# A change to a kernel

A Trainium2 kernel in raw Bass. Each change is traced through the code before it is run; then its result is given, and at the end why.

## The inputs

From the reference program:

~~~python
kernel_name = 'mk_prb_d1_jaxref_r4_a417ac'
_drawn_inputs = setup_inputs
def setup_inputs(seed: int=0):
    np.random.seed(seed)
    _w = jnp.asarray
    def _L0_attn_setup():
        import jax, jax.numpy as jnp
        import numpy as np
        D_MODEL = 256
        N_HEAD = 16
        HEAD_DIM = D_MODEL // N_HEAD
        key = jax.random.key(seed)
        k1, k2, k3 = jax.random.split(key, 3)
        x = jax.random.normal(k1, (2, 512, D_MODEL), dtype=jnp.float32)
        w_in = jax.random.normal(k2, (3 * D_MODEL, D_MODEL), dtype=jnp.float32) * (1.0 / np.sqrt(D_MODEL))
        w_out = jax.random.normal(k3, (D_MODEL, D_MODEL), dtype=jnp.float32) * (1.0 / np.sqrt(D_MODEL))
        return {'x': x, 'w_in': w_in, 'w_out': w_out}
    _L0_attn_in = _L0_attn_setup()
    def _L0_ffn_setup():
        import jax, jax.numpy as jnp
        import numpy as np
        DIM = 256
        def _reference_tuple_inner(x, W_r, W_k, W_v, mu_r, mu_k):
            B, T, C = x.shape
            x_prev = jnp.concatenate([jnp.zeros((B, 1, C), x.dtype), x[:, :-1, :]], axis=1)
            xr = mu_r * x + (1.0 - mu_r) * x_prev
            xk = mu_k * x + (1.0 - mu_k) * x_prev
            r = jax.nn.sigmoid(jnp.einsum('btc,dc->btd', xr, W_r))
            k = jnp.einsum('btc,dc->btd', xk, W_k)
            k_act = jnp.square(jax.nn.relu(k))
            out = r * jnp.einsum('btc,dc->btd', k_act, W_v)
            new_state = x[:, -1, :]
            return (out, new_state)
        key = jax.random.key(seed)
        ks = jax.random.split(key, 6)
        B, T, C = (8, 512, DIM)
        x = jax.random.normal(ks[0], (B, T, C), dtype=jnp.float32)
        s = 1.0 / np.sqrt(C)
        W_r = jax.random.uniform(ks[1], (C, C), jnp.float32, -s, s)
        W_k = jax.random.uniform(ks[2], (C, C), jnp.float32, -s, s)
        W_v = jax.random.uniform(ks[3], (C, C), jnp.float32, -s, s)
        mu_r = jax.random.uniform(ks[4], (C,), jnp.float32)
        mu_k = jax.random.uniform(ks[5], (C,), jnp.float32)
        return {'x': x, 'W_r': W_r, 'W_k': W_k, 'W_v': W_v, 'mu_r': mu_r, 'mu_k': mu_k}
    _L0_ffn_in = _L0_ffn_setup()
    _d = {'L0_attn_x': _L0_attn_in['x'], 'L0_attn_w_in': _L0_attn_in['w_in'], 'L0_attn_w_out': _L0_attn_in['w_out'], 'L0_ffn_W_r': _L0_ffn_in['W_r'], 'L0_ffn_W_k': _L0_ffn_in['W_k'], 'L0_ffn_W_v': _L0_ffn_in['W_v'], 'L0_ffn_mu_r': _L0_ffn_in['mu_r'], 'L0_ffn_mu_k': _L0_ffn_in['mu_k']}
    _x0 = _d['L0_attn_x']
    _d['L0_attn_x'] = jax.random.normal(jax.random.fold_in(jax.random.key(seed), 1), (2, 2048, 256), dtype=_x0.dtype)
    del _x0
    return _d
def setup_inputs(seed=0):
    import zlib
    import numpy as np
    out = dict(_drawn_inputs(seed))
    spreads = {}
    factors = {'L0_ffn_W_r': 3.308, 'L0_ffn_mu_r': 6.652}
    for name, (base, spread) in spreads.items():
        noise = np.random.default_rng([zlib.crc32(name.encode()), seed]).standard_normal(out[name].shape)
        drawn = base * np.exp(spread * noise) if base else spread * noise
        out[name] = jnp.asarray(drawn.astype(out[name].dtype))
    for name, factor in factors.items():
        out[name] = (out[name] * factor).astype(out[name].dtype)
    return out
~~~

## The kernel

This version passes the check below. Parts that the changes do not touch are left out, as marked.

~~~python
from contextlib import ExitStack
import concourse.bass as bass
from concourse import mybir
F32 = mybir.dt.float32
BF16 = mybir.dt.bfloat16
F32R = mybir.dt.float32r
ALU = mybir.AluOpType
ACT = mybir.ActivationFunctionType
AX_X = mybir.AxisListType.X
P = 128
B, T, C = 2, 2048, 256
H, HD = 16, 16
# ... lines 13 to 15 left out
CH = 512
NCH = T // CH
SUB = CH // P
NT = T // P
GH = 4
NG = H // GH
HW = 32
NEG = -1e30
LOWEST = -3e38
Q_PARTS = (0, 1, 0)
K_PARTS = (0, 0, 1)
ROWS = HD * len(Q_PARTS)
SHIFT_PARTS = 2
KROWS = ROWS + SHIFT_PARTS
HALF = 64
# ... lines 31 to 46 stand in the diff
KT0 = [SUB * u * (u + 1) // 2 for u in range(NCH + 1)]
KTILES = KT0[NCH]
SLOTS = KTILES * GH
OUT_AT = {**{(2, 8 + k): k for k in range(4)}, **{(3, k): 4 + k for k in range(16)}}
OUTS = B * NT
DIAGS = 8
# ... lines 53 to 55 left out
SRING = 3
MRING = 2
MBANKS = 2 * MRING
def piece(f):
    u = max(v for v in range(NCH) if PIECE0[v] <= f)
    js, pc = divmod(f - PIECE0[u], u + 1)
    j, s = divmod(js, SUB)
    return u, j, s, pc, (CH if pc < u else P * (s + 1))
def key_tiles(u):
    return SUB * (u + 1)
def first_query(u, kt):
# ... lines 67 to 79 stand in the diff
    return SPREAD[u, kt, half], KT0[u] + kt >= AHEAD_FROM
def score_uses(first, last):
    uses = []
    for u in range(NCH):
        for kt in range(key_tiles(u)):
            uses += [("scores", (KT0[u] + kt) * GH + at) for at in range(GH // 2)]
            if first and (u, kt) in FIRST_SV_AT:
# ... lines 87 to 98 stand in the diff
    def until(at):
        return HEAD_START * min(max(0, at - PIECES_FROM), PIECES_UNTIL - PIECES_FROM) // (PIECES_UNTIL - PIECES_FROM)
    return range(until(n * TOKEN_STEPS + step), until(n * TOKEN_STEPS + step + 1))
def build(nc, x, w_in_t, w_r_t, w_k_t, w_v_t, w_out_t, mu_rk, out):
    parts_d = nc.dram_tensor("parts_d", [2, 2 * B, C, T], F32, kind="Internal").ap()
    vpad_d = nc.dram_tensor("vpad_d", [B * NG, P, NT, GH * HW], F32, kind="Internal").ap()
    ffn_d = nc.dram_tensor("ffn_d", [B * T, C], F32, kind="Internal").ap()
    with ExitStack() as whole:
        ident = whole.enter_context(nc.sbuf_tensor("ident", [P, P], F32))
        w_out_sb = whole.enter_context(nc.sbuf_tensor("w_out_sb", [P, CC, C], F32))
        consts_ready = whole.enter_context(nc.semaphore("consts_ready"))
        ops = Operands(nc, whole, parts_d, vpad_d)
        stores = Stores(nc, whole)
        block = whole.enter_context(nc.Block())
        stage_tokens(nc, block, x, w_in_t, w_r_t, w_k_t, w_v_t, w_out_t, mu_rk,
                     parts_d, vpad_d, ffn_d, ident, w_out_sb, consts_ready, ops, stores)
        with ExitStack() as ctx:
            attn_t = ctx.enter_context(nc.sbuf_tensor("attn_t", [P, B * CC, T], F32))
            stage_attention(nc, block, ops, stores, ident, attn_t, ffn_d, w_out_sb, out)
class Stores:
# ... lines 119 to 121 left out
    def __init__(self, nc, ctx):
        def sem(name):
            return ctx.enter_context(nc.semaphore(name))
# ... lines 125 to 137 left out
class Operands:
    def __init__(self, nc, ctx, parts_d, vpad_d):
        def sb(name, shape, dt=F32):
            return ctx.enter_context(nc.sbuf_tensor(name, shape, dt))
        def sem(name):
            return ctx.enter_context(nc.semaphore(name))
        self.LOADS = len(Q_PARTS) * 2 * 16
        self.q_op = sb("q_op", [P, 2, GH // 2, T], F32R)
        self.k_op = sb("k_op", [P, 2, GH // 2, T], F32R)
        self.v_sb = sb("v_sb", [P, 2, NT, GH * HW])
        self.after = sb("after", [P, NT, GH, HD])
        self.v_after = sb("v_after", [P, 2, NT, GH * HW])
        self.keys_after = sb("keys_after", [P, P])
        self.ones = sb("ones", [P, P])
        self.mask16 = sb("mask16", [P, 2, P], BF16)
        self.pick16 = sb("pick16", [P, 2, P], BF16)
# ... lines 154 to 160 stand in the diff
        self.v_loaded = [sem("v_loaded0"), sem("v_loaded1")]
        self.piece_ready, self.piece_reduced = sem("piece_ready"), sem("piece_reduced")
        self.max_ready = sem("max_ready")
        self.hi_ready, self.shift_ready = sem("shift_hi_ready"), sem("shift_ready")
# ... lines 165 to 173 stand in the diff
        pool.memset(self.ones[:], 1.0).then_inc(self.consts_set, 1)
        pool.memset(self.mask16[:], 0.0).then_inc(self.consts_set, 1)
        pool.memset(self.pick16[:], 0.0).then_inc(self.consts_set, 1)
# ... lines 177 to 179 left out
        pool.affine_select(out=self.keys_after[:], in_=self.ones[:], compare_op=ALU.is_gt, fill=0.0, base=0,
                           pattern=[[-1, P]], channel_multiplier=1).then_inc(self.consts_made, 1)
        for e in range(2):
            rows = slice(e * HALF, (e + 1) * HALF)
            for half in range(2):
                pool.wait_ge(self.consts_made, 1 + 4 * e + 2 * half)
                mask, pick = self.mask16[rows, half], self.pick16[rows, half]
                pool.affine_select(out=mask, in_=mask, compare_op=ALU.is_ge, fill=NEG, base=half * HALF,
                                   pattern=[[-1, P]], channel_multiplier=1).then_inc(self.consts_made, 1)
                pool.wait_ge(self.consts_made, 2 + 4 * e + 2 * half)
                pool.affine_select(out=pick, in_=pick, compare_op=ALU.not_equal, fill=1.0, base=half * HALF,
# ... lines 191 to 195 left out
        for half in range(2):
            counts = self.v_after[:, half].rearrange("p t (h w) -> p t h w", w=HW)[:, :, :, HD:HW]
            pool.iota(counts, pattern=[[-P, NT], [0, GH], [0, HW - HD]], base=T - 1, channel_multiplier=-1,
                      allow_small_or_imprecise_dtypes=True).then_inc(self.consts_made, 1)
    def place_ones(self, sp):
        sp.wait_ge(self.consts_set, 5)
        for e in range(2):
            rows = self.k_op[e * HALF + ROWS:e * HALF + KROWS].rearrange("r p j (n w) -> r (p j n) w", w=P).bitcast(F32)
            sp.dma_start(rows, self.ones[0:SHIFT_PARTS].unsqueeze(1).broadcast_to([SHIFT_PARTS, GH * NT, P])).then_inc(self.ones_placed, 16)
    def load_scores(self, sp, i, p):
        for r in range(len(Q_PARTS)):
            for e in range(2):
                rows = slice(e * HALF + r * HD, e * HALF + (r + 1) * HD)
                sp.dma_start(self.q_op[rows, p].bitcast(F32),
                             self.parts_in[Q_PARTS[r], 0, i, p, e]).then_inc(self.q_loaded[p], 16)
                sp.dma_start(self.k_op[rows, p].bitcast(F32),
                             self.parts_in[K_PARTS[r], 1, i, p, e]).then_inc(self.k_loaded[p], 16)
    def load_chunk(self, sp, c):
        cols = slice(c * CH, (c + 1) * CH)
        for r in range(len(Q_PARTS)):
            for e in range(2):
                rows = slice(e * HALF + r * HD, e * HALF + (r + 1) * HD)
                sp.dma_start(self.q_op[rows, 0, :, cols].bitcast(F32),
                             self.parts_in[Q_PARTS[r], 0, 0, 0, e][:, :, cols]).then_inc(self.chunk_loaded[c], 16)
                sp.dma_start(self.k_op[rows, 0, :, cols].bitcast(F32),
                             self.parts_in[K_PARTS[r], 1, 0, 0, e][:, :, cols]).then_inc(self.chunk_loaded[c], 16)
    def loaded(self, p, groups):
# ... lines 223 to 233 stand in the diff
        pool.wait_ge(self.v_loaded[p], 16 * loads)
        values = self.v_sb[:, p].rearrange("p t (h w) -> p t h w", w=HW)
        for j in range(NT - 2, -1, -1):
# ... lines 237 to 239 left out
    def score_piece(self, pe, ps_m, ring, f, p, base):
        u, j, s, pc, width = piece(f)
        pe.wait_ge(self.piece_reduced, base + f + 1 + MRING - ring)
        q0 = u * CH + s * P
        for e in (1, 0):
            rows = slice(e * HALF, e * HALF + ROWS)
            last = pe.matmul(ps_m[:, f % ring * 2 + e, 0:width], self.q_op[rows, p, j, q0:q0 + P],
                             self.k_op[rows, p, j, pc * CH:pc * CH + width], start=True, stop=(pc < u))
        if pc == u:
            for k in range(2):
                for e in (1, 0):
                    half = slice(e * HALF, (e + 1) * HALF)
                    last = pe.matmul(ps_m[:, f % ring * 2 + e, s * P + k * HALF:width], self.pick16[half, k],
                                     self.mask16[half, k, k * HALF:P], start=False, stop=(k == 1))
        last.then_inc(self.piece_ready, 1)
    def reduce_piece(self, dve, ps_m, ring, f, base):
        u, j, s, pc, width = piece(f)
        dve.wait_ge(self.piece_ready, base + f + 1)
        bank = f % ring * 2
        both = self.part_max[:, u].rearrange("p (e j s) c -> p e j s c", j=GH // 2, s=SUB)[:, :, j, s, pc]
        dve.tensor_reduce(both, ps_m[:, bank:bank + 2, 0:width], AX_X, ALU.max).then_inc(self.piece_reduced, 1)
    def max_step(self, dve, k, u, n, reduced):
        by_head = [self.shift[:, u, :, part].rearrange("p s h -> p h s") for part in range(SHIFT_PARTS)]
        if k == 0:
            dve.wait_ge(self.piece_reduced, reduced + MRING)
            dve.tensor_reduce(self.row_max[:, u].rearrange("p h s -> p (h s)"), self.part_max[:, u, :, 0:u + 2], AX_X,
                              ALU.max).then_inc(self.max_ready, 1)
        if k == 1:
            dve.wait_ge(self.max_ready, n + 1)
            dve.tensor_scalar(by_head[0].bitcast(F32R), self.row_max[:, u], -1.0, None, ALU.mult).then_inc(self.hi_ready, 1)
        if k == 2:
# ... lines 271 to 276 stand in the diff
            if k == 0 and close:
                for step in range(MAX_STEPS):
                    self.max_step(dve, step, u, n0 + u, base + PIECE0[u + 1])
            elif 0 <= k < MAX_STEPS and not (u == NCH - 1 or close):
                self.max_step(dve, k, u, n0 + u, base + PIECE0[u + 1])
def stage_tokens(nc, block, x, w_in_t, w_r_t, w_k_t, w_v_t, w_out_t, mu_rk,
                 parts_d, vpad_d, ffn_d, ident, w_out_sb, consts_ready, ops, stores):
    with ExitStack() as ctx:
        def sb(name, shape, dt=F32):
            return ctx.enter_context(nc.sbuf_tensor(name, shape, dt))
        def ps(name, shape):
            return ctx.enter_context(nc.psum_tensor(name, shape, F32))
        def sem(name):
            return ctx.enter_context(nc.semaphore(name))
# ... lines 291 to 306 left out
        xn_t = sb("xn_t", [P, CC, CH + 1])
        mixed = sb("mixed", [P, 2, CC, CH])
        parts = sb("parts", [P, 2, 2, 2 * CC, CH])
        v_pad = sb("v_pad", [P, 2, SUB, H, HW])
        k_act = sb("k_act", [P, CC, CH])
# ... lines 312 to 315 left out
        ps_m = ps("ps_pieces", [P, 2, CH])
# ... lines 317 to 335 left out
        def _(sp):
# ... lines 337 to 339 left out
            def batch(b, last):
                for c in range(NCH):
# ... lines 342 to 364 left out
                    for part in range(2):
                        dst = parts_d[part].rearrange("(z b) (cc p) t -> b p z cc t", b=B, p=P)
                        for z in range(2):
                            sp.dma_start(dst[b, :, z, :, c * CH:(c + 1) * CH],
                                         parts[:, par, part, z * CC:(z + 1) * CC]).then_inc(parts_stored[par], 16)
# ... lines 370 to 385 left out
            sp.sem_inc(ops.piece_reduced, MRING)
            for half in range(2):
                sp.sem_inc(ops.shift_loaded[half], ops.SHIFTS)
# ... lines 389 to 391 left out
        def _(pool):
# ... lines 393 to 405 left out
            pool.memset(ident[:], 0.0).then_inc(setup_done, 1)
# ... lines 407 to 410 left out
            pool.memset(v_pad[:, :, :, :, HD:HW], 1.0).then_inc(setup_done, 1)
# ... lines 412 to 440 left out
        def _(dve):
# ... lines 442 to 502 left out
        def _(act):
# ... lines 504 to 506 left out
            def keep_tokens(n, first):
                act.wait_ge(xt_ready, n + 1)
                act.copy(xn_t[:, :, 0:1], zeros[:] if first else xn_t[:, :, CH:CH + 1]).then_inc(halo_ready, 1)
                act.wait_ge(halo_ready, n + 1)
                act.copy(xn_t[:, :, 1:CH + 1], ps_xt[:]).then_inc(xn_t_ready, 1)
            def high_part(n, par, j):
                act.wait_ge(qk_ready, n * 4 + j + 1)
                act.activation(parts[:, par, 0, j].bitcast(F32R), ps_qk[:, j % 2], ACT.Copy,
                               scale=SCALE if j < CC else 1.0).then_inc(hi_ready, 1)
            def keep_v(n, par, half):
# ... lines 517 to 525 stand in the diff
                    n = b * NCH + c
                    stores = b * 2 + c // 2
# ... lines 528 to 535 stand in the diff
                    high_part(n, par, 2)
                    high_part(n, par, 3)
                    if not (last and c == NCH - 1):
# ... lines 539 to 546 stand in the diff
                        act.activation(ffn[:, par, half * 2:half * 2 + 2], ps_vr[:, half], ACT.Sigmoid).then_inc(gate_ready, 1)
                    if not (last and c == NCH - 1):
                        keep_tokens(n + 1, c == NCH - 1)
# ... lines 550 to 555 left out
        def _(pe):
            def turn_tokens(n):
# ... lines 558 to 560 left out
                for cc in range(CC):
                    for s in range(SUB):
                        last = pe.transpose(ps_xt[:, cc, s * P:(s + 1) * P], xn[:, s, cc * P:(cc + 1) * P], ident[:])
                last.then_inc(xt_ready, 1)
            def project_qk(n, j):
# ... lines 566 to 569 left out
                for cc in range(CC):
                    last = pe.matmul(ps_qk[:, j % 2], w_in_sb[:, cc, j * P:(j + 1) * P],
                                     xn_t[:, cc, 1:CH + 1], start=(cc == 0), stop=(cc == CC - 1))
                last.then_inc(qk_ready, 1)
            def two_tiles(psum, half, lhs, weights):
                for s in range(2):
                    for cc in range(CC):
                        t = half * 2 + s
# ... lines 578 to 591 stand in the diff
                    some = pieces_beside_tokens(*at)
                    for f in some:
                        if f == 0:
# ... lines 595 to 605 stand in the diff
                    for j in range(2):
                        project_qk(n, j)
                        pieces(c, j)
                    for half in range(2):
                        pe.wait_ge(gate_ready, n * 2 + half + 1)
                        two_tiles(ps_vr[:, half], half, xn_t[:, :, 1:CH + 1], w_in_sb[:, :, 2 * C:3 * C]).then_inc(v_ready, 1)
# ... lines 612 to 642 left out
def stage_attention(nc, block, ops, stores, ident, attn_t, ffn_d, w_out_sb, out):
    with ExitStack() as ctx:
        def sb(name, shape, dt=F32):
            return ctx.enter_context(nc.sbuf_tensor(name, shape, dt))
        def ps(name, shape):
            return ctx.enter_context(nc.psum_tensor(name, shape, F32))
        def sem(name):
            return ctx.enter_context(nc.semaphore(name))
        probs = sb("probs", [P, PRING, CH])
        masked_weight = sb("masked_weight", [P, NCH, GH * SUB])
        diag_weight = sb("diag_weight", [P, 2, GH * SUB, P])
        sums = sb("sums", [P, 2, CH])
        turned = sb("turned", [P, CH])
        inv_denom = sb("inv_denom", [P, CH // HW])
        normed = sb("normed", [P, 2, CH])
        ps_s = ps("ps_s", [P, SRING, CH])
        ps_m = ps("ps_m", [P, MBANKS, CH])
        ps_o = ps("ps_o", [P, CH])
        weight_ready, diag_ready = sem("weight_ready"), sem("diag_ready")
        suffix_ready, v_after_ready = sem("suffix_ready"), sem("v_after_ready")
        scores_ready, probs_ready, probs_masked, probs_used = (
            sem("scores_ready"), sem("probs_ready"), sem("probs_masked"), sem("probs_used"))
# ... lines 665 to 670 left out
        y_ready, total_ready = sem("y_ready"), sem("total_ready")
        ffn_tiles = ffn_d.rearrange("(n s p) c -> n p s c", s=SUB, p=P)
        out_tiles = out.rearrange("(n s p) c -> n p s c", s=SUB, p=P)
        passed = sem("passed_mask")
# ... lines 675 to 682 stand in the diff
                 for buf in (v_sb, v_after) for half in range(ORING // 2)]
        def unit_of(i, p, u):
            return (i * 2 + p) * NCH + u
# ... lines 686 to 688 left out
        def _(sp):
            def keep_normed(i, p, u):
                sp.wait_ge(normed_ready, unit_of(i, p, u) + 3)
                for h in range(GH):
                    row = (p * GH + h) * HD
                    sp.dma_start(attn_t[row:row + HD, i, u * CH:(u + 1) * CH],
                                 normed[h * HW:h * HW + HD, u % 2]).then_inc(normed_stored[u % 2], 16)
# ... lines 696 to 698 left out
            def group(i, p, first=False, last=False):
# ... lines 700 to 705 left out
                ops.place_shift(sp, p, 2, unit_of(i, p, 2))
                if not last:
                    sp.wait_ge(masked_done, unit_of(i, p, 0) + 1)
                    sp.wait_ge(probs_used, weighed_to(unit_of(i, p, 0)))
# ... lines 710 to 712 left out
                ops.place_shift(sp, p, 3, unit_of(i, p, 3))
# ... lines 714 to 716 left out
                if not last:
                    ops.place_shift(sp, 1 - p, 0, unit_of(i, p, NCH))
# ... lines 719 to 726 left out
            sp.sem_inc(probs_ready, SRING)
# ... lines 728 to 738 left out
            for s in normed_stored:
                sp.wait_ge(s, STORES * (1 + B * NG * NCH // 2))
# ... lines 741 to 743 left out
        def _(pool):
            def spread_weight(u, n):
# ... lines 746 to 748 left out
                for d in range(DIAGS):
                    some = slice(d * GH * SUB // DIAGS, (d + 1) * GH * SUB // DIAGS)
# ... lines 751 to 757 left out
            def group(i, p, first=False, last=False):
                G = i * 2 + p
                for u in range(NCH):
                    if u == 2 and not last:
                        pool.wait_ge(v_after_ready, G * 4 + 4)
                        ops.add_up_after(pool, 1 - p, G + 1, i + 1 + p)
                    if last and u == 1:
                        pool.wait_ge(masked_done, unit_of(i, p, 0) + 1)
                        pool.wait_ge(probs_used, weighed_to(unit_of(i, p, 0)))
# ... lines 767 to 771 left out
                    if u == NCH - 1 and not last:
                        spread_weight(0, unit_of(i, p, NCH))
                    for kt in range(SUB * u, SUB * u + SUB):
                        for h in range(GH):
                            slot = (KT0[u] + kt) * GH + h
                            pool.wait_ge(probs_ready, G * SLOTS + slot + 1 + SRING)
                            pool.sem_inc(passed, 1)
                            blk = probs[:, slot % PRING, 0:P]
# ... lines 780 to 783 left out
                    if u < NCH - 1:
                        spread_weight(u + 1, unit_of(i, p, u + 1))
# ... lines 786 to 794 left out
        def _(act):
            def weight(n, u):
                act.wait_ge(max_ready, n + 1)
                act.activation(masked_weight[:, u], row_max[:, u].rearrange("p h s -> p (h s)"), ACT.Exp,
                               scale=-1.0).then_inc(weight_ready, 1)
            def keep_suffix(p, quad, n, bank):
# ... lines 801 to 810 stand in the diff
                act.wait_ge(normed_ready, n + 1)
                act.copy(sums[:, par], ps_o[:]).then_inc(sums_ready, 1)
            def group(i, p, first=False, last=False):
                G = i * 2 + p
                for u in range(NCH):
                    nxt = NCH if u == NCH - 1 else 0
                    for kt in range(key_tiles(u)):
                        width = CH - first_query(u, kt)
                        act.wait_ge(probs_used, G * KTILES + KT0[u] + kt + 1)
                        for h in range(GH):
# ... lines 821 to 840 stand in the diff
                    keep_sums(unit_of(i, p, NCH - 1), 1)
            stores.parts_and_values(act)
            for u in range(2):
                weight(u, u)
# ... lines 845 to 850 left out
        def _(dve):
            def norm_step(k, n, par, stored):
                blocks = turned[:].rearrange("p (b w) -> p b w", w=HW)
                if k == 0:
                    if n == 0:
                        stores.ffn(dve)
                    dve.wait_ge(normed_ready, n + 2)
                    dve.wait_ge(sums_ready, n + 2)
                    dve.transpose(turned[:], sums[:, par]).then_inc(turned_ready, 1)
                if k == 1:
                    dve.wait_ge(turned_ready, n + 1)
                    dve.reciprocal(inv_denom[:], blocks[:, :, HD]).then_inc(denom_ready, 1)
                if k == 2:
                    dve.wait_ge(denom_ready, n + 1)
                    dve.tensor_tensor(blocks[:, :, 0:HD], blocks[:, :, 0:HD],
                                      inv_denom[:].unsqueeze(2).broadcast_to([P, CH // HW, HD]), ALU.mult).then_inc(divided, 1)
                if k == 3:
                    dve.wait_ge(divided, n + 1)
                    dve.wait_ge(normed_stored[par], (stored + 1) * STORES)
                    dve.transpose(normed[:, par], turned[:]).then_inc(normed_ready, 1)
            def add_tile(k):
                n, t = divmod(k, SUB)
                dve.wait_ge(ffn_loaded[n % ORING], 16 * (n // ORING + 1))
                dve.wait_ge(y_ready, k + 1)
                dve.tensor_tensor(total[n % ORING][:, t], total[n % ORING][:, t], ps_m[:, k % MBANKS, 0:C],
                                  ALU.add).then_inc(total_ready, 1)
            def group(i, p, first=False, last=False):
                G = i * 2 + p
                for u in range(NCH):
                    for hs in range(key_tiles(u) * GH):
                        some, ahead = pieces_at(u, hs // GH, hs % GH // 2)
                        if hs % 2 == 0 and not (ahead and last):
                            base = (G + ahead) * PIECES
# ... lines 884 to 893 stand in the diff
                    for k in range(NORM_STEPS):
                        norm_step(k, unit_of(i, p, NCH - 1), 1, G * (NCH // 2) + (NCH - 1) // 2)
                    for k in range(len(OUT_AT), OUTS):
# ... lines 897 to 903 left out
        def _(pe):
            def wait_for_bank(what, which, i, p, first, last):
                uses = score_uses(first, last)
                G = i * 2 + p
                at = uses.index((what, which)) - SRING
                if at < 0:
                    if not first:
                        pe.wait_ge(probs_ready, G * SLOTS + at + 1 + SRING)
                elif uses[at][0] == "scores":
# ... lines 913 to 928 stand in the diff
                values = v_sb[:, p, tiles].rearrange("p s (h w) -> p (s h) w", w=HW)[:, :, 0:HD]
                width = SUB * GH * HD
                pe.matmul(ps_s[:, bank, 0:width], keys_after[:], values, start=True, stop=False)
                pe.matmul(ps_s[:, bank, 0:width], ones[:], after[:, tiles].rearrange("p s h d -> p (s h d)"),
                          start=False, stop=True).then_inc(suffix_ready, 1)
            def score_tile(u, kt, at, i, p, first, last):
                slot = (KT0[u] + kt) * GH + at
                h = HEAD_AT[at]
# ... lines 937 to 943 stand in the diff
                if kt == 0:
                    pe.wait_ge(sums_ready, n + 1)
                if kt < SUB * u:
                    pe.wait_ge(probs_ready, G * SLOTS + (KT0[u] + kt + 1) * GH + SRING)
                else:
                    pe.wait_ge(probs_masked, n * (SUB * GH) + (kt - SUB * u + 1) * GH)
                q0 = first_query(u, kt)
                for at, h in enumerate(HEAD_AT):
                    last = pe.matmul(ps_o[h * HW:(h + 1) * HW, q0:CH], v_sb[:, p, kt, h * HW:(h + 1) * HW],
                                     probs[:, ((KT0[u] + kt) * GH + at) % PRING, 0:CH - q0],
                                     start=(kt == 0), stop=(kt == key_tiles(u) - 1))
                last.then_inc(probs_used, 1)
            def masked_keys(p, u, G):
                pe.wait_ge(diag_ready, (G * NCH + u + 1) * DIAGS)
                pe.wait_ge(v_after_ready, G * 4 + 4)
                for s in range(SUB):
                    for h in range(GH):
                        last = pe.matmul(ps_o[h * HW:(h + 1) * HW, s * P:(s + 1) * P],
                                         v_after[:, p, u * SUB + s, h * HW:(h + 1) * HW],
                                         diag_weight[:, u % 2, h * SUB + s], start=False, stop=False)
                last.then_inc(masked_done, 1)
            def finish_unit(p, u, G, step):
                weigh_values(p, u, key_tiles(u) - LAG + step, G)
            def output_tile(k):
                n, t = divmod(k, SUB)
                b, c = divmod(n, NCH)
                if k < MBANKS:
                    pe.wait_ge(ops.piece_reduced, B * NG * PIECES + MRING)
                else:
                    pe.wait_ge(total_ready, k + 1 - MBANKS)
                pe.wait_ge(normed_stored[c % 2], ((b + 1) * NG * (NCH // 2) - (NCH // 2 - 1 - c // 2) + 1) * STORES)
                for cc in range(CC):
                    last = pe.matmul(ps_m[:, k % MBANKS, 0:C], attn_t[:, b * CC + cc, c * CH + t * P:c * CH + (t + 1) * P],
                                     w_out_sb[:, cc], start=(cc == 0), stop=(cc == CC - 1))
                last.then_inc(y_ready, 1)
            def between_scores(i, p, u, kt, first, last):
                G = i * 2 + p
                nxt = NCH if u == NCH - 1 else 0
                if kt == LAG - 1 and u > 0:
                    masked_keys(p, u - 1, G)
                elif kt == LAG - 1 and not first:
                    masked_keys(1 - p, NCH - 1, G - 1)
                if last and (u, kt) in OUT_AT:
# ... lines 987 to 1000 stand in the diff
                    pe.wait_ge(q_loaded[p], ops.loaded(p, i + 1))
                    pe.wait_ge(k_loaded[p], ops.loaded(p, i + 1))
                for u in range(NCH):
                    nxt = NCH if u == NCH - 1 else 0
                    pe.wait_ge(shift_loaded[u % 2], (G * (NCH // 2) + u // 2 + 2) * SHIFTS)
                    for kt in range(key_tiles(u)):
                        for at in range(GH):
                            score_tile(u, kt, at, i, p, first, last)
                            some, ahead = pieces_at(u, kt, at // 2)
                            if at % 2 == 0 and not (ahead and last):
                                for f in some:
# ... lines 1012 to 1014 left out
                                    ops.score_piece(pe, ps_m, MRING, f, 1 - p if ahead else p, (G + ahead) * PIECES)
                            if at == GH // 2 - 1:
                                between_scores(i, p, u, kt, first, last)
                            if at == GH - 1:
                                if kt >= LAG:
                                    weigh_values(p, u, kt - LAG, G)
                                elif u > 0:
                                    finish_unit(p, u - 1, G, kt)
                                elif not first:
                                    finish_unit(1 - p, NCH - 1, G - 1, kt)
                if last:
                    masked_keys(p, NCH - 1, G)
                    for step in range(LAG):
                        finish_unit(p, NCH - 1, G, step)
# ... lines 1029 to 1033 left out
            pe.wait_ge(ops.piece_reduced, HEAD_START + MRING)
# ... lines 1035 to 1063 left out
~~~

## The check

Each version is built for the chip and then run in the instruction-level simulator with its race detector on. The run must end, and the outputs must be finite and agree with the reference within bounds. A version can fail by a data race, a semaphore race, a deadlock, NaN or inf, wrong values, a read of memory that it has not written, or a refusal by the build. The simulator fills memory that was never written with NaN and refuses most reads of bytes that still belong to an earlier tile. The race detector takes semaphore waits and drains, with what follows from them, as order. Queue order serves between TensorE's matmuls and transposes, except in the row-tile case below; on another engine it does not order a compute instruction's write after an earlier compute instruction's read, whatever the distance. It also counts as data races, when nothing orders them, two engines on one PSUM bank and 32-partition quadrant, reads included; two matmuls from different row tiles of one tiling mode into one bank and quadrant; and two Pool instructions in which different Q7 cores both read or both write the same 16 partitions, the cores being counted from each operand's start partition. A wait on an engine's compute instruction covers its earlier compute instructions. Most reads of SBUF or PSUM bytes last written under another tensor's name are refused, padding included.

## Change 1, to the kernel above

~~~diff
--- before.py
+++ after.py
@@ -31,16 +31,15 @@
 HEAD_AT = (0, 2, 1, 3)
 PIECE0 = [SUB * (GH // 2) * u * (u + 1) // 2 for u in range(NCH + 1)]
 PIECES = PIECE0[NCH]
-AHEAD_FROM = 19
+AHEAD_FROM = 17
 HALVES = 2
 TOKEN_STEPS = 12
 PIECES_FROM = TOKEN_STEPS + 8
 PIECES_UNTIL = B * NCH * TOKEN_STEPS - 2
-TOKEN_SHIFT_AT = {(6, 0): 0, (6, 6): 1}
-SHIFT_AT = {(3, 3): 0, (3, 10): 1, (1, 2): 2, (2, 8): 3}
+WEIGHT_AT = {(3, 3): 0, (3, 10): 1, (1, 2): 2, (2, 8): 3}
 SV_AT = {(3, 2): 0, (3, 4): 1, (3, 7): 2, (3, 9): 3}
 FIRST_SV_AT = {(0, 0): 0, (0, 1): 1, (0, 2): 2, (0, 3): 3}
-MAX_STEPS = 3
+MAX_STEPS = 4
 NORM_STEPS = 4
 LAG = 2
 NORM_AT = GH * LAG + 1
@@ -67,13 +66,7 @@
     return P * max(0, kt - SUB * u)
 def spread_pieces():
     halves = [(u, kt, half) for u in range(NCH) for kt in range(key_tiles(u)) for half in range(HALVES)]
-    halves = halves[AHEAD_FROM * HALVES:] + halves[:AHEAD_FROM * HALVES]
-    room = [CH + 2 * (CH - first_query(u, kt)) for u, kt, _ in halves]
-    load = [P // 2 + piece(f)[4] for f in range(PIECES)]
-    behind = [sum(load[:f]) + load[f] // 2 for f in range(PIECES)]
-    until = [sum(room[:k + 1]) for k in range(len(halves))]
-    at = [next(k for k in range(len(halves)) if behind[f] * until[-1] < until[k] * sum(load)) for f in range(PIECES)]
-    return {where: [f for f in range(PIECES) if at[f] == k] for k, where in enumerate(halves)}
+    return {halves[(AHEAD_FROM * HALVES + f) % PIECES]: [f] for f in range(PIECES)}
 SPREAD = spread_pieces()
 HEAD_START = sum(len(SPREAD[u, kt, half]) for u, kt, half in SPREAD if KT0[u] + kt >= AHEAD_FROM)
 def pieces_at(u, kt, half):
@@ -87,12 +80,12 @@
                 uses.append(("own suffix", FIRST_SV_AT[u, kt]))
             if (u, kt) in SV_AT and not last:
                 uses.append(("suffix", SV_AT[u, kt]))
-            if (u, kt) in SHIFT_AT and not (u == NCH - 1 and last):
-                uses.append(("shift", SHIFT_AT[u, kt]))
             uses += [("scores", (KT0[u] + kt) * GH + at) for at in range(GH // 2, GH)]
     return uses
-def bank_of(what, which, first, last):
-    return (score_uses(first, last).index((what, which)) + 2 * first) % SRING
+def bank_of(what, which, G):
+    first, last = G == 0, G == B * NG - 1
+    before = sum(len(score_uses(g == 0, False)) for g in range(G))
+    return (before + score_uses(first, last).index((what, which))) % SRING
 def rows_of(h, rows):
     return slice(h // 2 * HALF, h // 2 * HALF + rows)
 def pieces_beside_tokens(n, step):
@@ -154,7 +147,7 @@
         self.part_max = sb("part_max", [P, NCH, GH * SUB, NCH + 1])
         self.row_max = sb("row_max", [P, NCH, GH, SUB])
         self.shift = sb("shift", [P, NCH, SUB, SHIFT_PARTS, GH])
-        self.shift_t = sb("shift_t", [SHIFT_PARTS * GH, 2, CH])
+        self.shift_t = sb("shift_t", [P, 2, HW])
         self.consts_set, self.consts_made = sem("consts_set"), sem("consts_made")
         self.q_loaded = [sem("q_loaded0"), sem("q_loaded1")]
         self.k_loaded = [sem("k_loaded0"), sem("k_loaded1")]
@@ -165,9 +158,10 @@
         self.after_ready = sem("after_ready")
         self.ones_placed = sem("ones_placed")
         self.chunk_loaded = [sem(f"chunk_loaded{c}") for c in range(NCH)]
-        self.shift_turned, self.shift_t_ready = sem("shift_turned"), sem("shift_t_ready")
+        self.shift_t_ready, self.shift_stored = sem("shift_t_ready"), sem("shift_stored")
         self.shift_loaded = [sem("shift_loaded0"), sem("shift_loaded1")]
         self.SHIFTS = SHIFT_PARTS * 2 * 16
+        self.shift_d = nc.dram_tensor("shift_d", [2, SHIFT_PARTS, 2, GH // 2, CH], F32, kind="Internal").ap()
         self.parts_in = parts_d.rearrange("r (z b) (cc g e j d) t -> r z (b cc) g e d j t", b=B, cc=CC, g=2, e=2, j=GH // 2)
         self.v_in = vpad_d.rearrange("(i g) p t f -> i g p t f", g=2)
     def set_constants(self, pool):
@@ -223,11 +217,16 @@
         return (groups - (p == 0)) * self.LOADS
     def place_shift(self, sp, p, u, n):
         sp.wait_ge(self.shift_t_ready, n + 1)
+        sp.wait_ge(self.shift_loaded[u % 2], (n // 2 + 1) * self.SHIFTS)
+        by_block = self.shift_d[u % 2].rearrange("r e j (s b w) -> b s (r e j) w", s=SUB, w=HW)
+        for b in range(P // HW):
+            sp.dma_start(by_block[b], self.shift_t[b * HW:(b + 1) * HW, u % 2]).then_inc(self.shift_stored, 16)
+        sp.wait_ge(self.shift_stored, (n + 1) * (P // HW) * 16)
         for part in range(SHIFT_PARTS):
             for e in range(2):
-                row, at = e * HALF + ROWS + part, part * GH + e * 2
+                row = e * HALF + ROWS + part
                 sp.dma_start(self.q_op[row:row + 1, p, :, u * CH:(u + 1) * CH].bitcast(F32),
-                             self.shift_t[at:at + 2, u % 2]).then_inc(self.shift_loaded[u % 2], 16)
+                             self.shift_d[u % 2, part, e].unsqueeze(0)).then_inc(self.shift_loaded[u % 2], 16)
     def load_values(self, sp, i, p):
         sp.dma_start(self.v_sb[:, p], self.v_in[i, p]).then_inc(self.v_loaded[p], 16)
     def add_up_after(self, pool, p, n, loads):
@@ -271,6 +270,11 @@
             dve.wait_ge(self.hi_ready, n + 1)
             dve.scalar_tensor_tensor(by_head[1], self.row_max[:, u], -1.0, by_head[0], ALU.mult,
                                      ALU.subtract).then_inc(self.shift_ready, 1)
+        if k == 3:
+            dve.wait_ge(self.shift_ready, n + 1)
+            if n >= 2:
+                dve.wait_ge(self.shift_stored, (n - 1) * (P // HW) * 16)
+            dve.transpose(self.shift_t[:, u % 2], self.shift[:, u].rearrange("p s r h -> p (s r h)")).then_inc(self.shift_t_ready, 1)
     def after_piece(self, dve, f, n0, base, close):
         for u in range(NCH):
             k = f + 1 - PIECE0[u + 1]
@@ -517,9 +521,6 @@
                 act.wait_ge(v_ready, n * 2 + half + 1)
                 act.copy(v_pad[:, par, 2 * half:2 * half + 2, :, 0:HD],
                          ps_vr[:, half].rearrange("p s (h d) -> p s h d", d=HD)).then_inc(v_pad_ready, 1)
-            def keep_shift(u):
-                act.wait_ge(ops.shift_turned, u + 1)
-                act.copy(ops.shift_t[:, u], ps_m[0:SHIFT_PARTS * GH, 0]).then_inc(ops.shift_t_ready, 1)
             def batch(b, last):
                 for c in range(NCH):
                     par = c % 2
@@ -528,8 +529,6 @@
                     act.wait_ge(parts_stored[par], stores * PARTS_STORED + CREDIT)
                     high_part(n, par, 0)
                     high_part(n, par, 1)
-                    if (n, 0) in TOKEN_SHIFT_AT:
-                        keep_shift(TOKEN_SHIFT_AT[n, 0])
                     act.wait_ge(v_stored[par], stores * (SUB * 16) + CREDIT)
                     keep_v(n, par, 0)
                     keep_v(n, par, 1)
@@ -539,8 +538,6 @@
                         take_root(n + 1)
                     act.wait_ge(kt_ready, n + 1)
                     act.activation(k_act[:], ps_xt[:], ACT.Relu).then_inc(relu_ready, 1)
-                    if (n, 6) in TOKEN_SHIFT_AT:
-                        keep_shift(TOKEN_SHIFT_AT[n, 6])
                     act.wait_ge(ffn_stored[par], stores * 16 + CREDIT)
                     for half in range(2):
                         act.wait_ge(r_ready, n * 2 + half + 1)
@@ -578,14 +575,6 @@
                         last = pe.matmul(psum[:, s], lhs[:, cc, t * P:(t + 1) * P], weights[:, cc],
                                          start=(cc == 0), stop=(cc == CC - 1))
                 return last
-            piece_behind_turn = {pieces_beside_tokens(*at).stop: u for at, u in TOKEN_SHIFT_AT.items()}
-            def turn_shift(u, pieces_before):
-                pe.wait_ge(ops.shift_ready, u + 1)
-                pe.wait_ge(ops.piece_reduced, pieces_before + MRING)
-                for s in range(SUB):
-                    last = pe.transpose(ps_m[0:SHIFT_PARTS * GH, 0, s * P:(s + 1) * P],
-                                        ops.shift[:, u, s].rearrange("p r h -> p (r h)"), ident[:])
-                last.then_inc(ops.shift_turned, 1)
             def batch(b, last_batch):
                 def pieces(c, step):
                     at = (b * NCH + c, step)
@@ -595,11 +584,7 @@
                             pe.wait_ge(ops.consts_made, 10)
                         if f in PIECE0:
                             pe.wait_ge(ops.chunk_loaded[PIECE0.index(f)], 2 * ops.LOADS)
-                        if f in piece_behind_turn:
-                            pe.wait_ge(ops.shift_t_ready, piece_behind_turn[f] + 1)
                         ops.score_piece(pe, ps_m, 1, f, 0, 0)
-                    if at in TOKEN_SHIFT_AT:
-                        turn_shift(TOKEN_SHIFT_AT[at], some.stop)
                 for c in range(NCH):
                     n = b * NCH + c
                     pe.wait_ge(xn_t_ready, n + 1)
@@ -675,8 +660,7 @@
         STORES = GH * 16
         USED = PRING // GH
         q_op, k_op, v_sb, after, v_after = ops.q_op, ops.k_op, ops.v_sb, ops.after, ops.v_after
-        keys_after, ones, row_max, shift, shift_t = ops.keys_after, ops.ones, ops.row_max, ops.shift, ops.shift_t
-        shift_turned, shift_t_ready, shift_loaded, SHIFTS = ops.shift_turned, ops.shift_t_ready, ops.shift_loaded, ops.SHIFTS
+        keys_after, ones, row_max, shift_loaded, SHIFTS = ops.keys_after, ops.ones, ops.row_max, ops.shift_loaded, ops.SHIFTS
         q_loaded, k_loaded, after_ready, max_ready, shift_ready = (
             ops.q_loaded, ops.k_loaded, ops.after_ready, ops.max_ready, ops.shift_ready)
         total = [buf[:, 0, half * 8:half * 8 + 8].rearrange("p (s a) f -> p s (a f)", s=SUB)
@@ -801,10 +785,6 @@
                 act.wait_ge(suffix_ready, n + 1)
                 act.copy(v_after[:, p, quad * SUB:(quad + 1) * SUB].rearrange("p s (h w) -> p (s h) w", w=HW)[:, :, 0:HD],
                          ps_s[:, bank, 0:SUB * GH * HD].rearrange("p (f d) -> p f d", d=HD)).then_inc(v_after_ready, 1)
-            def keep_shift(u, n, earlier, bank):
-                act.wait_ge(shift_turned, n + 1)
-                act.wait_ge(shift_loaded[u % 2], (earlier + 1) * SHIFTS)
-                act.copy(shift_t[:, u % 2], ps_s[0:SHIFT_PARTS * GH, bank]).then_inc(shift_t_ready, 1)
             def keep_sums(n, par):
                 act.wait_ge(masked_done, n + 2)
                 act.wait_ge(probs_used, weighed_to(n + 1))
@@ -821,20 +801,17 @@
                             slot = (KT0[u] + kt) * GH + h
                             act.wait_ge(scores_ready, G * SLOTS + slot + 1)
                             act.activation(probs[:, slot % PRING, 0:width],
-                                           ps_s[:, bank_of("scores", slot, first, last), 0:width], ACT.Exp).then_inc(probs_ready, 1)
+                                           ps_s[:, bank_of("scores", slot, i * 2 + p), 0:width], ACT.Exp).then_inc(probs_ready, 1)
                             if h != GH // 2 - 1:
                                 continue
                             if first and (u, kt) in FIRST_SV_AT:
                                 keep_suffix(0, FIRST_SV_AT[u, kt], FIRST_SV_AT[u, kt],
-                                            bank_of("own suffix", FIRST_SV_AT[u, kt], first, last))
+                                            bank_of("own suffix", FIRST_SV_AT[u, kt], i * 2 + p))
                             if (u, kt) in SV_AT and not last:
                                 keep_suffix(1 - p, SV_AT[u, kt], (G + 1) * 4 + SV_AT[u, kt],
-                                            bank_of("suffix", SV_AT[u, kt], first, last))
-                            if (u, kt) in SHIFT_AT and not (nxt and last):
-                                v = SHIFT_AT[u, kt]
-                                weight(unit_of(i, p, v + nxt), v)
-                                keep_shift(v, unit_of(i, p, v + nxt), (G + (nxt > 0)) * (NCH // 2) + v // 2,
-                                           bank_of("shift", v, first, last))
+                                            bank_of("suffix", SV_AT[u, kt], i * 2 + p))
+                            if (u, kt) in WEIGHT_AT and not (nxt and last):
+                                weight(unit_of(i, p, WEIGHT_AT[u, kt] + nxt), WEIGHT_AT[u, kt])
                         if kt == LAG - 1 and not (first and u == 0):
                             keep_sums(unit_of(i, p, u - 1), (u - 1) % 2)
                 if last:
@@ -884,10 +861,10 @@
                             for f in some:
                                 ops.reduce_piece(dve, ps_m, MRING, f, base)
                                 ops.after_piece(dve, f, unit_of(i, p, NCH * ahead), base, f + 1 == PIECES)
-                        norm, between = divmod(hs - NORM_AT, HALVES)
-                        if 0 <= norm < NORM_STEPS and not between and not (first and u == 0):
-                            norm_step(norm, unit_of(i, p, u - 1), (u - 1) % 2,
-                                      G * (NCH // 2) + (u - 1) // 2)
+                        for back, since in ((1, hs), (2, hs + key_tiles(u - 1) * GH)):
+                            k, between = divmod(since - NORM_AT, GH)
+                            if 0 <= k < NORM_STEPS and not between and u - back >= -1 and not (first and u < back):
+                                norm_step(k, unit_of(i, p, u - back), (u - back) % 2, unit_of(i, p, u - back) // 2)
                         if last and hs % GH == GH - 1 and (u, hs // GH) in OUT_AT:
                             add_tile(OUT_AT[u, hs // GH])
                 if last:
@@ -913,16 +890,8 @@
                     pe.wait_ge(probs_ready, G * SLOTS + uses[at][1] + 1 + SRING)
                 elif uses[at][0] == "own suffix":
                     pe.wait_ge(v_after_ready, uses[at][1] + 1)
-                elif uses[at][0] == "suffix":
+                else:
                     pe.wait_ge(v_after_ready, (G + 1) * 4 + uses[at][1] + 1)
-                else:
-                    pe.wait_ge(shift_t_ready, unit_of(i, p, uses[at][1] + (NCH if uses[at][1] < 2 else 0)) + 1)
-            def turn_shift(u, n, bank):
-                pe.wait_ge(shift_ready, n + 1)
-                for s in range(SUB):
-                    last = pe.transpose(ps_s[0:SHIFT_PARTS * GH, bank, s * P:(s + 1) * P],
-                                        shift[:, u, s].rearrange("p r h -> p (r h)"), ident[:])
-                last.then_inc(shift_turned, 1)
             def sum_suffix(p, quad, n, bank):
                 pe.wait_ge(after_ready, (n + 1) * (NT - 1))
                 tiles = slice(quad * SUB, (quad + 1) * SUB)
@@ -937,7 +906,7 @@
                 rows = rows_of(h, KROWS)
                 q0 = first_query(u, kt)
                 wait_for_bank("scores", slot, i, p, first, last)
-                pe.matmul(ps_s[:, bank_of("scores", slot, first, last), 0:CH - q0], k_op[rows, p, h % 2, kt * P:(kt + 1) * P],
+                pe.matmul(ps_s[:, bank_of("scores", slot, i * 2 + p), 0:CH - q0], k_op[rows, p, h % 2, kt * P:(kt + 1) * P],
                           q_op[rows, p, h % 2, u * CH + q0:(u + 1) * CH], start=True, stop=True).then_inc(scores_ready, 1)
             def weigh_values(p, u, kt, G):
                 n = G * NCH + u
@@ -987,14 +956,10 @@
                     output_tile(OUT_AT[u, kt])
                 if first and (u, kt) in FIRST_SV_AT:
                     wait_for_bank("own suffix", FIRST_SV_AT[u, kt], i, p, first, last)
-                    sum_suffix(0, FIRST_SV_AT[u, kt], 0, bank_of("own suffix", FIRST_SV_AT[u, kt], first, last))
+                    sum_suffix(0, FIRST_SV_AT[u, kt], 0, bank_of("own suffix", FIRST_SV_AT[u, kt], i * 2 + p))
                 if (u, kt) in SV_AT and not last:
                     wait_for_bank("suffix", SV_AT[u, kt], i, p, first, last)
-                    sum_suffix(1 - p, SV_AT[u, kt], G + 1, bank_of("suffix", SV_AT[u, kt], first, last))
-                if (u, kt) in SHIFT_AT and not (nxt and last):
-                    v = SHIFT_AT[u, kt]
-                    wait_for_bank("shift", v, i, p, first, last)
-                    turn_shift(v, unit_of(i, p, v + nxt), bank_of("shift", v, first, last))
+                    sum_suffix(1 - p, SV_AT[u, kt], G + 1, bank_of("suffix", SV_AT[u, kt], i * 2 + p))
             def group(i, p, first=False, last=False):
                 G = i * 2 + p
                 if not first:
~~~

### Trace

1. The hunks, in order.
   - Constants: `AHEAD_FROM` 19 to 17. `TOKEN_SHIFT_AT` is gone, `SHIFT_AT` becomes `WEIGHT_AT`, and `MAX_STEPS` goes from 3 to 4.
   - `spread_pieces`: one piece per half tile.
   - `score_uses` and `bank_of`: no "shift" use; `ps_s` banks are counted across groups.
   - `shift_t` becomes [128, 2, 32]. `shift_stored` and DRAM `shift_d` are new; `shift_turned` goes.
   - `place_shift`: SBUF to DRAM to `q_op`.
   - `max_step`: k == 3 is a DVE transpose.
   - Token stage: ACT `keep_shift` and PE `turn_shift` are removed.
   - Attention: the same removals in `ps_s`, and norm steps four slots apart, spilling into the next unit.

2. Spread. KT0 = [0, 4, 12, 24, 40], so there are 80 halves. PIECE0 = [0, 8, 24, 48, 80], so PIECES = 80. `halves[(34 + f) % 80]` is a bijection, so every key read by `pieces_at` exists. Pieces 0..45 fall at halves 34..79 (tiles 17..39, ahead) and 46..79 at halves 0..33 (tiles 0..16). HEAD_START = 46. f = 48 stays outside the token stage, so the token stage needs only chunks 0, 1 and 2 (f = 0, 8, 24). 80 is even, so `f % ring` continues across groups.

3. Max steps. Unit 0 of the next group runs k = 0..3 at f = 7..10, tiles 20..22. Unit 1 runs at f = 23..26, tiles 28..30. Unit 2 runs at f = 47..50, halves 1..4. Unit 3 closes at f = 79, half 33, tile 16. Units 0 and 1 of group 0 end at f = 26, inside the token stage's 46 pieces.

4. Transpose layout. `shift[:, u]` flattens to 32 columns c = s*8 + r*4 + h. 32x32 blocks give `shift_t[b*32 + c, w] = shift[b*32 + w, c]`. `by_block[b]` runs s, (r e j), w with query s*128 + b*32 + w, and `part_max` has h = e*2 + j. So `shift_d[r, e, j, query]` is right, and `unsqueeze(0)` [1, 2, 512] fits the `q_op` slice. The DVE transpose works in 32x32 blocks by the Trainium skill's VectorE page, which is exactly this use.

5. Is the store legal with a [4, 8, 32] destination and a [32, 32] source? Both hold 1024 elements in the same order, and the SBUF side steps partitions only in dim 0. The old `place_shift` paired [1, 2, 512] with [2, 512], so exact shape equality was not demanded, though a size-1 dim is weaker evidence. A residual build risk stays; no printed line refuses it.

6. Semaphores of `place_shift`. Each unit adds 4*16 = 64 to `shift_stored`, and SP waits for (n + 1)*64 before reading `shift_d`, so the data has landed (the DMA page orders DMAs only through the full completion count). Reuse of `shift_d[u % 2]` waits for `shift_loaded` >= (n//2 + 1)*64. For n = 0 the `sem_inc` of SHIFTS meets it; for n = 2, unit 0's four loads must be in. Two units' increments never mix.

7. Reuse of `shift_t`: DVE for n >= 2 waits for (n - 1)*64, i.e. unit n-2 stored. For n = 2 that is 64, unit 0. Can it deadlock? Unit 2 waits at tile 2 for unit 0, which PE needed at tile 0. Unit 3 waits at tile 16 for unit 1, needed at tile 4. The next unit 0 waits at tile 22 for unit 2, needed at tile 12. The next unit 1 waits at tile 30 for unit 3, needed at tile 24. All are met beforehand.

8. Write after read on `shift[:, u]`: k == 1 of unit n+4 waits `max_ready` n+5, set by a later DVE instruction than unit n's transpose, so that read is covered. `row_max[:, u]` is also read by ACT `weight`. Its next write comes a group later, after DVE has waited on a `sums_ready` that ACT issued after that weight: read at tile 27, `sums_ready` in the next group's tile 2, write at its tile 20. For v = 2, the read is at tile 6 and the write at the next tile 0, with unit 1's and unit 2's sums between. Closed.

9. Writes to `q_op` shift rows: the last readers are the earlier group of the same p. The new chain runs from PE `piece_ready` through the DVE reduce and transpose, `shift_t_ready`, then SP. For the next unit 0 those pieces sit at tile 17 and later of group G, after all matmuls of G-1. Piece matmuls read only the first ROWS rows.

10. Banks. Uses per group: 168 first, 164 middle, 160 last. Starting offsets mod 3 are 0, 0, 2, 1, continuous. The old `2 * first` also gave continuity (2 + 172 = 174). For `at` = -3 the wait is probs_ready >= 160G - 2 + SRING, slot 157 of the group before, and the last three uses there are slots 157..159. The `else` branch now covers only "suffix". Group 0's first use moves from bank 2 to bank 0. The waits before it are partly left out, but the first three uses had no bank waits before either and covered all three banks.

11. Token stage removal. `score_piece` with ring 1 waits for f + 2, i.e. all f earlier reductions plus the credit of 2, so `ps_m` needs no shift wait. The first ring-2 piece, 46, follows the wait for `HEAD_START + MRING`.

12. Norm steps. Back 1 fires at hs 9, 13, 17, 21. Unit 0 has only 16 hs, so k = 2, 3 of the previous unit 3 fire in u = 1 at hs 1 and 5 through back 2 (since = hs + 16). For u = 2, back 2 gives since >= 32, k >= 5, nothing. u = 0 with back 2 gives -2, excluded. In the first group `u < back` drops units that do not exist. `unit // 2` for 4G-1 is 2G-1, as before. Each step runs once, in order, before unit 0's k = 0 at hs 9.

13. Does the later norm jam ACT or SP? `keep_sums(n)` waits `normed_ready` n+1, units up to n-2, so unit 0's sums at (1, 1) do not need the delayed unit. SP's `keep_normed` for unit 3 now ends at tile 5. If `place_shift` of unit 1 stood behind it, PE at tile 4 would stall and DVE's half-8 piece with it. That SP order is in left-out lines and decides this point; the printed lines do not show it. `place_shift` of unit 2 is needed only at tile 12. Ahead pieces now start at tile 17; the printed SP wait before the left-out lines that precede `place_shift` 3 is computed from `unit_of(i, p, 0)`.

14. Last group: own pieces end at tile 16, the first `output_tile` is at tile 20, and its wait for 320 + MRING is met. Tile 16 of `OUT_AT`, at (3, 12), needs unit 0 stored, normed by (1, 5).

15. Weighing. No fault follows from the printed lines. The riskiest new access is the reload from `shift_d`, closed by `sp.wait_ge(self.shift_stored, (n + 1) * (P // HW) * 16)`. The remaining risks are the store's unequal shapes (build) and SP's hidden order around the delayed norm (deadlock). The forecast is a pass.

Verdict before the run: it passes the check (chance of passing: 81 in 100).

### Result

The version passed the check. It also gave the right result on a Trainium2 chip.

## Why change 1 passed

A near version failed with a data race:

~~~text
PsumBankConflict: PSUM bank conflict (core 0): PE WRITE(ps_s) and the earlier Activation READ(ps_s) both use PSUM bank 0, partitions 0-31, and nothing orders them: the earlier instruction is Activation instruction #272 and engine PE is only synchronized with Activation instructions through #271.
Prior Instruction I-5030 : ACT Activation wait:S[scores_ready]>=159 out=[dt.float32@probs_set+7168:[[8192, 128], [1, 128]]] in=[dt.float32@ps_s_set:[[1536, 128], [1, 128]], 0, 1, 0] func=ActivationFunctionType.Exp  update:S[probs_ready]++1
[cut]
~~~

From that version to this one:

~~~diff
--- before.py
+++ after.py
@@ -83,6 +83,8 @@
             uses += [("scores", (KT0[u] + kt) * GH + at) for at in range(GH // 2, GH)]
     return uses
-def bank_of(what, which, first, last):
-    return (score_uses(first, last).index((what, which)) + 2 * first) % SRING
+def bank_of(what, which, G):
+    first, last = G == 0, G == B * NG - 1
+    before = sum(len(score_uses(g == 0, False)) for g in range(G))
+    return (before + score_uses(first, last).index((what, which))) % SRING
 def rows_of(h, rows):
     return slice(h // 2 * HALF, h // 2 * HALF + rows)
@@ -800,13 +802,13 @@
                             act.wait_ge(scores_ready, G * SLOTS + slot + 1)
                             act.activation(probs[:, slot % PRING, 0:width],
-                                           ps_s[:, bank_of("scores", slot, first, last), 0:width], ACT.Exp).then_inc(probs_ready, 1)
+                                           ps_s[:, bank_of("scores", slot, i * 2 + p), 0:width], ACT.Exp).then_inc(probs_ready, 1)
                             if h != GH // 2 - 1:
                                 continue
                             if first and (u, kt) in FIRST_SV_AT:
                                 keep_suffix(0, FIRST_SV_AT[u, kt], FIRST_SV_AT[u, kt],
-                                            bank_of("own suffix", FIRST_SV_AT[u, kt], first, last))
+                                            bank_of("own suffix", FIRST_SV_AT[u, kt], i * 2 + p))
                             if (u, kt) in SV_AT and not last:
                                 keep_suffix(1 - p, SV_AT[u, kt], (G + 1) * 4 + SV_AT[u, kt],
-                                            bank_of("suffix", SV_AT[u, kt], first, last))
+                                            bank_of("suffix", SV_AT[u, kt], i * 2 + p))
                             if (u, kt) in WEIGHT_AT and not (nxt and last):
                                 weight(unit_of(i, p, WEIGHT_AT[u, kt] + nxt), WEIGHT_AT[u, kt])
@@ -905,5 +907,5 @@
                 q0 = first_query(u, kt)
                 wait_for_bank("scores", slot, i, p, first, last)
-                pe.matmul(ps_s[:, bank_of("scores", slot, first, last), 0:CH - q0], k_op[rows, p, h % 2, kt * P:(kt + 1) * P],
+                pe.matmul(ps_s[:, bank_of("scores", slot, i * 2 + p), 0:CH - q0], k_op[rows, p, h % 2, kt * P:(kt + 1) * P],
                           q_op[rows, p, h % 2, u * CH + q0:(u + 1) * CH], start=True, stop=True).then_inc(scores_ready, 1)
             def weigh_values(p, u, kt, G):
@@ -955,8 +957,8 @@
                 if first and (u, kt) in FIRST_SV_AT:
                     wait_for_bank("own suffix", FIRST_SV_AT[u, kt], i, p, first, last)
-                    sum_suffix(0, FIRST_SV_AT[u, kt], 0, bank_of("own suffix", FIRST_SV_AT[u, kt], first, last))
+                    sum_suffix(0, FIRST_SV_AT[u, kt], 0, bank_of("own suffix", FIRST_SV_AT[u, kt], i * 2 + p))
                 if (u, kt) in SV_AT and not last:
                     wait_for_bank("suffix", SV_AT[u, kt], i, p, first, last)
-                    sum_suffix(1 - p, SV_AT[u, kt], G + 1, bank_of("suffix", SV_AT[u, kt], first, last))
+                    sum_suffix(1 - p, SV_AT[u, kt], G + 1, bank_of("suffix", SV_AT[u, kt], i * 2 + p))
             def group(i, p, first=False, last=False):
                 G = i * 2 + p
~~~

`wait_for_bank` looks back `SRING` uses, so the banks must rotate unbroken across groups. Removing the "shift" uses leaves 168 uses in the first group and 164 in a middle one. `bank_of` now adds `before`, and the starts of the eight groups mod 3 are 0, 0, 2, 1, 0, 2, 1, 0.

The near version kept `(score_uses(first, last).index((what, which)) + 2 * first) % SRING`. In group 0, slots 157, 158 and 159 have indices 165 to 167 and take banks 2, 0, 1. Group 1's first use then restarts at bank 0, while its wait is `probs_ready` >= 161, which covers the Activation read of slot 157 only.

The message's prior read waits `scores_ready` >= 159, which is slot 158, in bank 0. PE is synchronized through #271 and the read is #272, one short. The PE write is likely slot 0 of group 1; the message does not name it. The kernel before the change was protected by 172 uses plus 2 = 174 and 168 in a middle group, both multiples of 3.

The rule, that two engines may not be unordered on one PSUM bank and quadrant, comes from the message and the Trainium skill's PSUM page.

The trace in hindsight. The forecast was right. Step 10 decided it: continuous banks and the wait on slot 157.

Step 10, "Starting offsets mod 3 are 0, 0, 2, 1": `NG` is 16 // 4 = 4 and `B * NG` is 8, so there are eight starts: 0, 0, 2, 1, 0, 2, 1, 0. The rotation still holds.

Step 14, "its wait for 320 + MRING is met": the wait is 8 * 80 + 2, which is 640 + MRING. The own pieces still end at tile 16, before the first `output_tile` at tile 20.

The pass settles step 5's doubt about the unequal DMA shapes. It also settles step 13's doubt about a stall around the delayed norm; that step rested on left-out lines.

To carry over. When a change removes uses from a ring whose wait looks back a fixed number of uses across group boundaries, recount each group's uses modulo the ring size. Then check that the slot waited for is the last user of the same bank.
